# A change to a kernel

A Trainium2 kernel in raw Bass. Each change is traced through the code before it is run; then its result is given, and at the end why.

## The inputs

The reference program's inputs, by name, type and shape:

~~~text
x: float32 [12500, 128]
src: int32 [200000]
dst: int32 [200000]
edge_attr_64: float32 [200000, 64]
L0_gnn_W1: float32 [256, 128]
L0_gnn_b1: float32 [128]
L0_gnn_W2: float32 [128, 1]
L0_gnn_b2: float32 [1]
L0_gnn_Wl: float32 [128, 128]
L0_gnn_bl: float32 [128]
L1_gnn_W1: float32 [320, 128]
L1_gnn_b1: float32 [128]
L1_gnn_ln_g: float32 [128]
L1_gnn_ln_b: float32 [128]
L1_gnn_W2: float32 [128, 128]
L1_gnn_b2: float32 [128]
L1_gnn_gate_w: float32 [64, 1]
L1_gnn_gate_b: float32 [1]
L1_gnn_W_ih: float32 [384, 128]
L1_gnn_b_ih: float32 [384]
L1_gnn_W_hh: float32 [384, 128]
L1_gnn_b_hh: float32 [384]
~~~

## The kernel

This version passes the check below. Parts that the changes do not touch are left out, as marked.

~~~python
from contextlib import ExitStack, contextmanager
import concourse.bass as bass
from concourse import mybir
from concourse.alu_op_type import AluOpType as ALU
ACT = mybir.ActivationFunctionType
F32 = mybir.dt.float32
BF16 = mybir.dt.bfloat16
I32 = mybir.dt.int32
I16 = mybir.dt.int16
P = 128
N = 12500
E = 200000
D = 128
DE = 64
TILES = -(-N // P)
LASTROWS = N - (TILES - 1) * P
CHUNKS = -(-E // P)
BLOCKS = -(-(CHUNKS + TILES - 1) // P)
STEPS = BLOCKS * P
G = 8
R = 4
GROUPS = STEPS // G
BODIES = GROUPS // R
ROW = 2048
KEYROWS = ROW
EP = 125
EC = E // EP
# ... lines 28 to 33 stand in the diff
        ap, engines=(engine,), min_val=0, max_val=most,
        skip_runtime_bounds_check_because="the schedule bounds them")
    return values
# ... lines 37 to 39 left out
    def sem(name):
        held.append(nc.alloc_semaphore(name))
        return held[-1]
# ... lines 43 to 82 left out
    sb = lambda name, shape, dt: ctx.enter_context(nc.sbuf_tensor(name, shape, dt))
    sem = s.sem
# ... lines 85 to 96 left out
    w_in, zeroed, chain = sem("weights_in"), sem("w_zeroed"), sem("w_chain")
    turned, copied, folded, rows_done = sem("w_turned"), sem("w_copied"), sem("w_folded"), sem("rows_done")
# ... lines 99 to 193 left out
    plan, total, at = [], 2, 0
# ... lines 195 to 198 left out
        total, at = total + adds, left
    return plan
def sorted_at():
    _, before, adds, _, left = sort_plan()[-1]
# ... lines 203 to 209 left out
    turned = 0
    for n, (e, before, adds, at, left) in enumerate(sort_plan()):
# ... lines 212 to 244 left out
    turned = 0
    for e, before, adds, at, left in sort_plan():
# ... lines 247 to 258 left out
    turned = 0
    for e, before, adds, at, left in sort_plan():
# ... lines 261 to 267 left out
def prepare_stage(nc, s, ins):
    with ExitStack() as ctx:
        sb = lambda name, shape, dt: ctx.enter_context(nc.sbuf_tensor(name, shape, dt))
        sem = s.sem
# ... lines 272 to 274 left out
        dkey = sb("dkey", [P, EC], I32)
        dst_next = sb("dst_next", [P, EC], I32)
        padkey = sb("padkey", [P, P], I32)
# ... lines 278 to 282 left out
        turn = ctx.enter_context(nc.psum_tensor("turn", [P, 16, P], F32))
        xtp = ctx.enter_context(nc.psum_tensor("xtp", [P, 2, 4, P], F32))
        abp = ctx.enter_context(nc.psum_tensor("abp", [P, 2, 2, 2 * D], F32))
        load_weights, store_weights, turn_weights, fold_weights, clear_weights, beside = weights_work(
            nc, s, ins, ctx, turn)
        edges_in, w_in, x_pad = sem("edges_in"), sem("w_in"), sem("x_pad")
        x_in = [sem(f"x_in{i}") for i in range(4)]
        sort_dve, sort_turn, sort_evac = sem("sort_dve"), sem("sort_turn"), sem("sort_evac")
        dkey_made, keys_out = sem("dkey_made"), sem("keys_out")
# ... lines 292 to 295 left out
        NG = TILES // 2
# ... lines 297 to 299 left out
        with nc.Block() as block:
            @block.sync
            def _(sp):
# ... lines 303 to 324 left out
                load_weights(sp)
# ... lines 326 to 341 stand in the diff
                        load_x(i + 4)
# ... lines 343 to 353 left out
                sp.wait_ge(sort_dve, done)
# ... lines 355 to 361 stand in the diff
                nc.gpsimd.memset(xs[:, (NG - 1) % 4, 1, :], 0.0).then_inc(x_pad, 1)
# ... lines 363 to 438 left out
def regroup_stage(nc, s, ins):
    with ExitStack() as ctx:
        sb = lambda name, shape, dt: ctx.enter_context(nc.sbuf_tensor(name, shape, dt))
        sem = s.sem
# ... lines 443 to 445 left out
        edge, key, features = sb("edge_idx", [P, 1], I32), sb("edge_key_rows", [P, 1], I32), sb("ef_rows", [P, DE], F32)
        turn = ctx.enter_context(nc.psum_tensor("turn_again", [P, 16, P], F32))
# ... lines 448 to 451 left out
        order_out, edge_in, fetched, moved = sem("order_out"), sem("edge_in"), sem("fetched"), sem("moved")
# ... lines 453 to 457 left out
        with nc.Block() as block:
            @block.sync
            def _(sp):
                with sp.If(unsorted(sp, mybir.EngineType.SP)):
# ... lines 462 to 471 left out
                    with sp.Fori(0, CHUNKS - 1) as c:
# ... lines 473 to 476 left out
                        sp.dma_start(s.grouped_features[bass.ds(c * P, P), :], features[:, :]).then_inc(moved, 16)
                        sp.wait_ge(moved, c * 32 + 32)
# ... lines 479 to 485 stand in the diff
            def _(pool):
                with pool.If(unsorted(pool, mybir.EngineType.Pool)):
# ... lines 488 to 532 left out
def schedule_stage(nc, s):
    LAYERS = (0, 1)
    OFFSET = 2048
    with ExitStack() as ctx:
        def sb(name, shape, dt):
            return [ctx.enter_context(nc.sbuf_tensor(f"{name}_{l}", shape, dt)) for l in LAYERS]
        def sem(name):
            return [s.sem(f"{name}_{l}") for l in LAYERS]
        lastkey, ends_i = sb("lastkey", [P, BLOCKS], I32), sb("ends_i", [P, BLOCKS], I32)
        ends, ended = sb("ends", [P, BLOCKS], F32), sb("ended", [P, BLOCKS, TILES + 1], BF16)
        cnt, size, key, last_step, first_step, rank, offset = (
            sb(n, [TILES, w], F32) for n, w in (("cnt", 2), ("size", 1), ("key", 1), ("last_step", 1),
                                                ("first_step", 1), ("rank", 1), ("offset", 1)))
        offset_i, offset_parts = sb("offset_i", [TILES, 1], I32), sb("offset_parts", [TILES, 2], I32)
        key_sq, size_sq, size_row = (sb(n, [TILES, TILES], F32) for n in ("key_sq", "size_sq", "size_row"))
        before, smaller = sb("before", [TILES, TILES], F32), sb("smaller", [TILES, TILES], F32)
# ... lines 549 to 553 left out
        tile_i, order_i = sb("tile_i", [BLOCKS, P], I16), sb("order_i", [1, TILES], I16)
        columns = sb("columns_sb", [P, GROUPS, 2, G], I32)
# ... lines 556 to 561 stand in the diff
        place_in_bank, few_tiles = sb("place_in_bank_sb", [BLOCKS, 16, G], I16), sb("few_tiles_sb", [BLOCKS, 16, 3], I16)
# ... lines 563 to 567 left out
        few = [ctx.enter_context(nc.psum_tensor(f"few_{l}", [P, 512], F32)) for l in LAYERS]
# ... lines 569 to 572 left out
        chunk_turned = few[1][0:BLOCKS, 128:128 + P]
        tile_turned = [few[l][0:BLOCKS, 256:256 + P] for l in LAYERS]
        turned = ctx.enter_context(nc.psum_tensor("keys_turned", [P, 2, 4, P], F32))
# ... lines 576 to 578 left out
        chunk_made, rows_in, tiles_made, made, stored = (
            sem("chunk_made"), sem("rows_in"), sem("tiles_made"), sem("made"), sem("stored"))
        order_made = sem("order_made")
        setup, chunk_copied, chunk_up, edges_made = (
            s.sem("sched_setup"), s.sem("chunk_copied"), s.sem("chunk_up"), s.sem("edges_made"))
# ... lines 584 to 587 left out
        with nc.Block() as block:
            @block.sync
            def _(sp):
                for l, keys in enumerate((s.keys0, s.keys1)):
                    view = keys[0:STEPS, :].rearrange("(p j) e -> p j e", j=BLOCKS)[:, :, P - 1:P]
                    with nc.allow_non_contiguous_dma(reason="one key of each chunk"):
                        sp.dma_start(lastkey[l][:, :].rearrange("p (j a) -> p j a", a=1), view).then_inc(last_in[l], 16)
# ... lines 595 to 600 stand in the diff
                    sp.wait_ge(tiles_made[l], 1)
                    sp.dma_start(s.tile_of[l].rearrange("a (b p) -> (a b) p", p=P), tile_i[l][:, :]).then_inc(stored[l], 16)
# ... lines 603 to 608 left out
                for l in LAYERS:
                    sp.wait_ge(made[l], 1 + len(widths))
                    sp.dma_start(s.columns[l][:, :, :, :], columns[l][:, :, :, :]).then_inc(stored[l], 16)
                    sp.wait_ge(rows_made[l], 2)
# ... lines 613 to 619 stand in the diff
                    pool.wait_ge(chunk_made[l], 1)
                    for b in range(BLOCKS):
# ... lines 622 to 672 left out
            def _(dve):
# ... lines 674 to 750 left out
                for l in LAYERS:
# ... lines 752 to 779 left out
                    dve.tensor_scalar(few_tiles[l][:, :, 2:3], most[l][:, :, :], -1.0, float(TILES + 1),
                                      ALU.mult, ALU.add).then_inc(sides[l], 1)
                for l in LAYERS:
# ... lines 783 to 790 stand in the diff
                        dve.tensor_copy(stepkey[l][:, b * P:e * P],
                                        turned[:, n % 2].rearrange("p k e -> p (k e)")[:, 0:(e - b) * P]
# ... lines 793 to 817 left out
PAIRS = TILES // 2
START0, START1 = 19, 18
# ... lines 820 to 826 stand in the diff
            steps(o * R + q, q, o, most=most)
            nodes(o * R + q, q, o)
    body(0)
    with engine.Fori(1, 4) as o:
        for q in range(R):
            steps(o * R + q, q, o, early=True)
    for o in range(4, THREE // R + 2):
        body(o)
    with engine.Fori(THREE // R + 2, TWO // R) as o:
# ... lines 836 to 843 stand in the diff
def most_tiles(g, most):
    if isinstance(g, int):
        return 0 if g < THREE else 3 if g < TWO else 2
    return most
def pair_at(start, q, o, phase):
# ... lines 849 to 853 left out
# ... lines 854 to 859 stand in the diff
    return not isinstance(g, int) or g >= n
def layer0_stage(nc, s, ins):
    W = D + 1
    LAST = START0 + 4 * (PAIRS - 1) + 15
    with ExitStack() as ctx:
        sb = lambda name, shape, dt: ctx.enter_context(nc.sbuf_tensor(name, shape, dt))
        ps = lambda name, shape, dt: ctx.enter_context(nc.psum_tensor(name, shape, dt))
        sem = s.sem
# ... lines 868 to 879 left out
# ... lines 880 to 885 stand in the diff
        slot = [(k // 3, (k % 3) * W) for k in range(G)]
        w_in, zeroed, steps_in = sem("w2_in"), sem("zeroed"), sem("steps_in")
# ... lines 888 to 890 left out
        hotT_made, pre_made, pre_used, dotted = sem("hotT_made"), sem("pre_made"), sem("pre_used"), sem("dotted")
        sig_made, mask_made, hotw_made = sem("sig_made"), sem("mask_made"), sem("hotw_made")
        scattered, added = sem("scattered_up"), sem("added")
        issue, act_go, sp_go, dve_go = sem("issue"), sem("act_go"), sem("sp_go"), sem("dve_go")
        tile_order = sb("order_row", [1, TILES], I16)
        step_rows = sb("step_rows0", [2, STEPS], I16)
# ... lines 897 to 901 left out
        sums, half, den, has_edges, ka, kx = (
            sb(n, [P, 2, 1], F32) for n in ("sums", "half", "den", "has_edges", "ka", "kx"))
# ... lines 904 to 923 left out
        with nc.Block() as block:
            @block.sync
            def _(sp):
# ... lines 927 to 930 left out
                def load_spread(g, q):
                    row = s.place_rows[0].rearrange("s e -> (s e)").rearrange("(a n) -> a n", a=1)
                    sp.dma_start(spread[q][:, :], row[:, bass.ds(g * (G * P), G * P)].to_broadcast([P, G * P])
                                 ).then_inc(spread_in[q], 16)
# ... lines 935 to 960 left out
                with nc.allow_non_contiguous_dma(reason="a row for every partition"):
                    sp.dma_start(w2[:, :], ins["L0_gnn_W2"].rearrange("d a -> a d").to_broadcast([P, D])
                                 ).then_inc(w_in, 16)
                    sp.dma_start(b2[:, :], ins["L0_gnn_b2"].rearrange("(a d) -> a d", a=1).to_broadcast([P, 1])
                                 ).then_inc(w_in, 16)
                sp.dma_start(wl[:, :], ins["L0_gnn_Wl"]).then_inc(w_in, 16)
# ... lines 967 to 972 stand in the diff
                    sp.wait_ge(hotT_made, (o - 1) * R + q + 1)
                    sp.sem_inc(sp_go, 1)
                    load_spread(g, q)
                    sp.wait_ge(hotw_made, (o - 1) * (2 * R) + 2 * q + 2)
                    sp.sem_inc(sp_go, 1)
# ... lines 978 to 983 stand in the diff
# ... lines 984 to 1004 left out
                    if i is not None:
# ... lines 1006 to 1012 stand in the diff
# ... lines 1013 to 1036 left out
            def _(pe):
# ... lines 1038 to 1040 left out
                def steps(g, q, o, early=False, most=0):
                    if has(g, 0):
                        par = q % 2
                        tiles = load_values(nc, mybir.EngineType.PE, tile_of[0:1, bass.ds(g * G, G)], TILES - 1)
                    folds = most_tiles(g - 1, most) if has(g, 1) else 0
# ... lines 1046 to 1051 stand in the diff
                                pe.wait_ge(pre_used, g * 2 + half - 1)
                            for k in range(4 * half, 4 * half + 4):
# ... lines 1054 to 1059 stand in the diff
                        for k in range(G):
                            if k % 4 == 0:
                                pe.wait_ge(hotw_made, g * 2 + k // 4 - 1)
                            there = out[:, v % 2, 0:W] if k == 0 else out[:, v % 2, bass.ds(places[k], W)]
                            last = nc.tensor.matmul(there, hotw[v % 2][:, k, :], bx[v][:, k, D:D + W],
                                                    start=(k == 0), stop=(k == G - 1))
                        last.then_inc(scattered, 3)
                    elif has(g, 1):
                        v = (q - 1) % R
                        for k in range(G):
                            bank, at = slot[k]
                            if k % 4 == 0:
                                pe.wait_ge(hotw_made, g * 2 + k // 4 - 1)
                            if used(g, 2) and at == 0:
                                pe.wait_ge(added, (g - 2) * G + min(k + 3, G))
                            last = nc.tensor.matmul(out[:, bank, at:at + W], hotw[v % 2][:, k, :],
                                                    bx[v][:, k, D:D + W], start=True, stop=True)
                            if k in (2, 5, 7):
                                last.then_inc(scattered, 1)
# ... lines 1079 to 1111 left out
            def _(act):
# ... lines 1113 to 1115 left out
                def steps(g, q, o, early=False, most=0):
                    par, other = q % 2, 1 - q % 2
                    if has(g, 0):
                        act.wait_ge(spread_in[q], o * 16 + 16)
                        if used(g, 1):
                            act.wait_ge(hotT_made, g)
                        act.sem_inc(act_go, 1)
                        nc.scalar.activation(off[:, :], spread[q][:, :], ACT.Square,
                                             bias=s.minus_part[:, 0:1]).then_inc(off_made, 1)
                        act.wait_ge(off_made, g + 1)
                        if used(g, 2):
                            act.wait_ge(pre_made, g * 2 - 2)
# ... lines 1128 to 1133 stand in the diff
                            act.wait_ge(mask_made, g - 2)
                        act.sem_inc(act_go, 1)
                        nc.scalar.activation(sig[:, other, :], logit[:, other, :], ACT.Sigmoid,
                                             bias=b2[:, 0:1]).then_inc(sig_made, 1)
                        act.wait_ge(sig_made, g)
                        if used(g, 3):
                            act.wait_ge(hotw_made, g * 2 - 4)
# ... lines 1141 to 1146 stand in the diff
                        tiles = tile_pair(mybir.EngineType.Activation, i)
# ... lines 1148 to 1333 left out
def layer1_stage(nc, s, ins, result):
    W = D + 1
    LAST = START1 + 4 * (PAIRS - 1) + 17
    with ExitStack() as ctx:
# ... lines 1338 to 1354 stand in the diff
        sq = sb("sq", [P, 4, D], BF16)
        off, off_made = sb("off1", [P, G * P], F32), sem("off1_made")
        ss, lnv, rstd = (sb(n, [P, 2, G], F32) for n in ("ss", "lnv", "rstd1"))
# ... lines 1358 to 1364 stand in the diff
        cols_in = [sem(f"cols1_in{q}") for q in range(R)]
# ... lines 1366 to 1372 stand in the diff
        scaled, z_made = sem("z_scaled"), sem("z_made")
        scattered, added = sem("scattered1_up"), sem("added1")
        fixed = out[:, 2:3, 0:3 * D].rearrange("p a d -> p (a d)")
        fixed_made = sem("fixed1_made")
        issue, act_go, sp_go, dve_go = sem("issue1"), sem("act_go1"), sem("sp_go1"), sem("dve_go1")
# ... lines 1378 to 1383 left out
        sums, aggT, xT = ([sb(f"{n}{t}", [P, P], F32) for t in range(2)] for n in ("sums", "aggT", "xT"))
# ... lines 1385 to 1393 left out
        sums_made, T_made, T_evac, gru_made, gru_read = (
            sem("sums_made"), sem("T_made"), sem("T_evac"), sem("gru_made"), sem("gru_read"))
        gates_up, new_made, t1_made, t2_made, wx_made = (
            sem("gates_up"), sem("new_made"), sem("t1_made"), sem("t2_made"), sem("wx_made"))
# ... lines 1398 to 1403 stand in the diff
            r = i * 2 + t
            return load_values(nc, engine, tile_order[0:1, bass.ds(r, 1)], TILES - 2)[0]
        def tile_at(start, q, o, phase):
            for t in range(2):
                i = pair_at(start, q, o, phase + 2 * t)
                if i is not None:
                    return i, t
            return None, 0
        with nc.Block() as block:
            @block.sync
            def _(sp):
# ... lines 1415 to 1418 left out
                def load_spread(g, q):
                    row = s.place_rows[1].rearrange("s e -> (s e)").rearrange("(a n) -> a n", a=1)
                    sp.dma_start(spread[q % 2][:, :], row[:, bass.ds(g * (G * P), G * P)].to_broadcast([P, G * P])
                                 ).then_inc(spread_in[q % 2], 16)
                for q in range(R):
# ... lines 1424 to 1429 stand in the diff
                for q in range(2):
                    load_spread(q, q)
                row = lambda name, n: ins[name].rearrange("(a d) -> a d", a=1).to_broadcast([P, n])
                sp.dma_start(ln_g[:, :], row("L1_gnn_ln_g", D)).then_inc(w_in, 16)
# ... lines 1434 to 1453 stand in the diff
                    i, t = tile_at(START1, q, o, 2)
# ... lines 1455 to 1469 left out
                    if i is not None:
# ... lines 1471 to 1473 left out
                        for t in range(2):
                            if isinstance(tiles[t], int):
                                sp.dma_start(result[(TILES - 1) * P:N, :],
# ... lines 1477 to 1494 stand in the diff
                        sp.wait_ge(hotw_made, (o - 1) * (2 * R) + 2 * q + 2)
                        sp.sem_inc(sp_go, 1)
# ... lines 1497 to 1508 stand in the diff
                pool.wait_ge(zeroed, 1)
# ... lines 1510 to 1522 left out
                with pool.Fori(1, BODIES) as o:
                    for q in range(R):
                        pool.wait_ge(cols_in[q], o * 16 + 16)
                        pool.wait_ge(pre_used, (o - 1) * (3 * R) + 3 * q + 3)
                        pool.sem_inc(issue, 1)
# ... lines 1528 to 1535 stand in the diff
                def turn_sums(q, o):
# ... lines 1537 to 1569 stand in the diff
                    folds = most_tiles(g - 3, most) if has(g, 3) else 0
# ... lines 1571 to 1612 left out
# ... lines 1613 to 1627 stand in the diff
                        act.sem_inc(act_go, 1)
# ... lines 1629 to 1642 left out
                    if i is not None and not early:
                        act.wait_ge(T_made, i * 2 + t + 1)
# ... lines 1645 to 1651 stand in the diff
                                act.wait_ge(ss_made, g * 2 - 2 + half)
                            act.sem_inc(act_go, 1)
# ... lines 1654 to 1667 left out
                def nodes(g, q, o):
# ... lines 1669 to 1695 left out
                    if i is not None:
# ... lines 1697 to 1704 left out
                        act.sem_inc(act_go, 1)
                        nc.scalar.activation(g_rstd[:, :], g_lnv[:, :], ACT.Exp, scale=-0.5).then_inc(g_rstd_made, 1)
# ... lines 1707 to 1718 stand in the diff
                dve.wait_ge(zeroed, R + 3)
# ... lines 1720 to 1861 left out
def program(nc, ins, out):
    with ExitStack() as ctx:
        s = Shared()
        sb = lambda name, shape, dt: ctx.enter_context(nc.sbuf_tensor(name, shape, dt))
        sem = lambda name: ctx.enter_context(nc.semaphore(name))
        s.lane, s.minus_part, s.one = sb("lane", [P, P], F32), sb("minus_part", [P, 1], F32), sb("one", [P, 1], F32)
        s.ident_b, s.ident_f = sb("ident_b", [P, P], BF16), sb("ident_f", [P, P], F32)
        s.ones_f = sb("ones_f", [1, P], F32)
        s.tile_of = [nc.dram_tensor(f"tile_of{l}", (1, STEPS), I16).ap() for l in range(2)]
        s.place_in_bank = [nc.dram_tensor(f"place_in_bank{l}", (1, STEPS), I16).ap() for l in range(2)]
# ... lines 1872 to 1877 stand in the diff
        s.keys0 = nc.dram_tensor("keys0", (KEYROWS, P), I32).ap()
        s.keys1 = nc.dram_tensor("keys1", (STEPS, P), I32).ap()
        s.falls, s.unsorted = sb("falls", [P, 1], F32), sb("unsorted", [1, 1], I32)
        s.edge_key = nc.dram_tensor("edge_key", (E, 1), I32).ap()
        s.order = nc.dram_tensor("order", (KEYROWS * P, 1), I32).ap()
        s.grouped_features = nc.dram_tensor("grouped_features", (E, DE), F32).ap()
# ... lines 1884 to 1888 left out
        s.w1cd, s.w1e = sb("w1cd", [P, 2 * D], F32), sb("w1e", [DE, D], F32)
# ... lines 1890 to 1906 left out
        with ExitStack() as late:
            s.acc = late.enter_context(nc.sbuf_tensor("acc", [P, TILES + 2, D + 1], F32))
# ... lines 1909 to 1927 left out
~~~

## The check

Each version is built for the chip and then run in the instruction-level simulator with its race detector on. The run must end, and the outputs must be finite and agree with the reference within bounds. A version can fail by a data race, a semaphore race, a deadlock, NaN or inf, wrong values, a read of memory that it has not written, or a refusal by the build. The simulator fills memory that was never written with NaN and refuses most reads of bytes that still belong to an earlier tile.

## Change 1, to the kernel above

~~~diff
--- before.py
+++ after.py
@@ -28,6 +28,12 @@
 BASE = 1 << 28
 LOW = (1 << 14) - 1
 PAD = BASE | (LOW << 14)
+TURNED = 1280
+EF_GROUPS = -(-E // TURNED)
+EF_COLUMNS = (EF_GROUPS - 1) * TURNED + TURNED
+LAST_CHUNK = EF_COLUMNS // P - 1
+EF_REST = E - (EF_GROUPS - 1) * TURNED
+assert EF_REST % 5 == 0 and EF_REST <= TURNED // 2 and (CHUNKS - 1 + G) * P <= EF_COLUMNS
 assert N <= LOW and EP * EC == E and BODIES * R * G == STEPS and E % P == 64
 def load_values(nc, engine, ap, most):
     _, values = nc.values_load_multi_w_load_instructions(
@@ -326,16 +332,8 @@
                 sp.dma_start(s.bx[0:N, D:2 * D], ins["x"][:, :]).then_inc(x_copied, 16)
                 sp.wait_ge(dkey_made, 2)
                 flat = s.keys1.rearrange("r e -> (r e)")
-                whole = (E // P) * P
-                cut = whole - (EP - 1) * EC
-                sp.dma_start(flat[0:(EP - 1) * EC].rearrange("(p c) -> p c", c=EC),
-                             dkey[0:EP - 1, :]).then_inc(keys_out, 16)
-                sp.dma_start(flat[(EP - 1) * EC:whole].rearrange("(a c) -> a c", a=1),
-                             dkey[EP - 1:EP, 0:cut]).then_inc(keys_out, 16)
-                sp.dma_start(flat[whole:whole + 64].rearrange("(a c) -> a c", a=1),
-                             padkey[0:1, 0:64]).then_inc(keys_out, 16)
-                sp.dma_start(flat[whole + 64:whole + P].rearrange("(a c) -> a c", a=1),
-                             dkey[EP - 1:EP, cut:EC]).then_inc(keys_out, 16)
+                sp.dma_start(flat[0:E].rearrange("(p c) -> p c", c=EC), dkey[0:EP, :]).then_inc(keys_out, 16)
+                sp.dma_start(flat[E:E + 64].rearrange("(a c) -> a c", a=1), padkey[0:1, 0:64]).then_inc(keys_out, 16)
                 sp.dma_start(s.keys1[CHUNKS:STEPS, :], padkey[0:STEPS - CHUNKS, :]).then_inc(keys_out, 16)
                 for i in range(NG):
                     if i + 4 < NG:
@@ -355,7 +353,7 @@
                 sp.dma_start(s.keys0.rearrange("(p c) e -> p (c e)", p=P),
                              keys[left].bitcast(I32)[:, :]).then_inc(keys_out, 16)
                 sp.wait_ge(x_copied, 16)
-                sp.wait_ge(keys_out, 16 * 6)
+                sp.wait_ge(keys_out, 16 * 4)
             @block.gpsimd
             def _(pool):
                 pool.wait_ge(xT_made, NG - 4)
@@ -479,7 +477,7 @@
                         sp.sem_inc(go_sp, 1)
                     sp.dma_start(edge[:, :], s.order[E - P:E, :]).then_inc(edge_in, 16)
                     sp.wait_ge(fetched, CHUNKS * 32)
-                    sp.dma_start(flat[CHUNKS * P - 64:CHUNKS * P, :], key[64:P, :]).then_inc(moved, 16)
+                    sp.dma_start(flat[E - 64:E, :], key[64:P, :]).then_inc(moved, 16)
                     sp.dma_start(s.grouped_features[E - P:E, :], features[:, :]).then_inc(moved, 16)
                     sp.wait_ge(moved, CHUNKS * 32)
             @block.gpsimd
@@ -556,6 +554,9 @@
         one = lambda name, shape, dt: ctx.enter_context(nc.sbuf_tensor(name, shape, dt))
         side_rows = one("side_rows", [P, BLOCKS, P], I32)
         edge_i, chunk_x = one("edge_i", [BLOCKS, P], I16), one("chunk_x", [P, BLOCKS], F32)
+        chunk_row, in_last = one("chunk_row", [BLOCKS, 16, G], F32), one("in_last", [BLOCKS, 16, G], F32)
+        lasts, start = one("lasts", [BLOCKS, 16, 1], F32), one("start", [BLOCKS, 16, 1], F32)
+        pieces, parts_made = one("pieces_sb", [BLOCKS, 16, 3], I16), s.sem("parts_made")
         tile_x, ne, eq = sb("tile_x", [P, BLOCKS], F32), sb("ne", [BLOCKS, 16, G], F32), sb("eq", [BLOCKS, 16, G], F32)
         by_group, rank_in, mid, mids = (sb(n, [BLOCKS, 16, G], F32) for n in ("by_group", "rank_in", "mid", "mids"))
         second, most = sb("second", [BLOCKS, 16, 1], F32), sb("most", [BLOCKS, 16, 1], F32)
@@ -595,6 +596,9 @@
                 for l in LAYERS:
                     sp.wait_ge(order_made[l], 1)
                     sp.dma_start(s.tile_order[l][:, :], order_i[l][:, :]).then_inc(stored[l], 16)
+                sp.wait_ge(parts_made, 6)
+                sp.dma_start(s.pieces.rearrange("a (b n) -> (a b) n", b=BLOCKS),
+                             pieces.rearrange("b g k -> b (g k)")).then_inc(stored[1], 16)
                 sp.wait_ge(edges_made, 1)
                 sp.dma_start(s.edge_of.rearrange("a (b p) -> (a b) p", p=P), edge_i[:, :]).then_inc(stored[1], 16)
                 for l in LAYERS:
@@ -613,7 +617,7 @@
                     sp.dma_start(s.place_rows[l].rearrange("(b p) e -> p b e", p=P),
                                  place_rows[l][:, :, :]).then_inc(stored[l], 16)
                 for l in LAYERS:
-                    sp.wait_ge(stored[l], 16 * (6 + l))
+                    sp.wait_ge(stored[l], 16 * (6 + 2 * l))
             @block.gpsimd
             def _(pool):
                 for l, keys in enumerate((s.keys0, s.keys1)):
@@ -783,8 +787,22 @@
                     dve.wait_ge(counted_up[l], 1)
                     if l == 0:
                         dve.wait_ge(chunk_up, 1)
-                        dve.tensor_scalar(edge_i[:, :], chunk_turned, 2.0, float((E - P) // 64),
-                                          ALU.mult, ALU.min).then_inc(edges_made, 1)
+                        dve.tensor_scalar(edge_i[:, :], chunk_turned, float(LAST_CHUNK), None,
+                                          ALU.min).then_inc(edges_made, 1)
+                        dve.tensor_copy(chunk_row[:, :, :],
+                                        chunk_turned.rearrange("b (g k) -> b g k", k=G)).then_inc(parts_made, 1)
+                        dve.tensor_tensor(in_last[:, :, :], ne[1][:, :, :], mid[1][:, :, :], ALU.add).then_inc(parts_made, 1)
+                        dve.wait_ge(parts_made, 2)
+                        dve.reduce_sum(lasts[:, :, :], in_last[:, :, :], axis=mybir.AxisListType.X).then_inc(parts_made, 1)
+                        dve.tensor_scalar(pieces[:, :, 0:1], chunk_row[:, :, 0:1], float(CHUNKS - 1), None, ALU.min)
+                        dve.wait_ge(parts_made, 3)
+                        dve.scalar_tensor_tensor(start[:, :, :], lasts[:, :, :], -1.0, chunk_row[:, :, G - 1:G],
+                                                 ALU.mult, ALU.add).then_inc(parts_made, 1)
+                        dve.tensor_scalar(pieces[:, :, 2:3], lasts[:, :, :], -1.0, float(G),
+                                          ALU.mult, ALU.add).then_inc(parts_made, 1)
+                        dve.wait_ge(parts_made, 4)
+                        dve.tensor_scalar(pieces[:, :, 1:2], start[:, :, :], 1.0, float(CHUNKS - 1),
+                                          ALU.add, ALU.min).then_inc(parts_made, 1)
                     for n, (b, e) in enumerate(quads):
                         n += l * len(quads)
                         dve.wait_ge(turned_up, n + 1)
@@ -820,7 +838,7 @@
 FILL = 9
 THREE, TWO = 40, 76
 assert THREE % R == 0 and THREE * G > 3 * TILES and TWO % R == 0 and TWO * G > 6 * (TILES - 1)
-assert TILES % 2 == 0
+assert TILES % 2 == 0 and THREE + 4 + EF_GROUPS + 4 <= GROUPS and 2 * R + THREE + 4 + EF_GROUPS >= GROUPS
 def loop_slots(engine, steps, nodes, last):
     def body(o, most=0):
         for q in range(R):
@@ -836,8 +854,10 @@
         body(o, 3)
     for o in range(TWO // R, TWO // R + 2):
         body(o)
-    with engine.Fori(TWO // R + 2, BODIES) as o:
+    with engine.Fori(TWO // R + 2, BODIES - 2) as o:
         body(o, 2)
+    for o in range(BODIES - 2, BODIES):
+        body(o)
     for g in range(GROUPS, last + 1):
         steps(g, g % R, g // R)
         nodes(g, g % R, g // R)
@@ -854,6 +874,11 @@
     return i
 def later(i, n):
     return not isinstance(i, int) or i >= n
+def ef_group(g, back, most):
+    i = g - (THREE + 4) - back
+    if isinstance(g, int):
+        return i if 0 <= i < EF_GROUPS else None
+    return i if most else None
 def has(g, back):
     return not isinstance(g, int) or 0 <= g - back < GROUPS
 def used(g, n):
@@ -880,6 +905,12 @@
         tiny = sb("tiny", [P, 1], F32)
         pre = ps("pre", [P, G, D], F32)
         out = ps("scattered", [P, 3, 512], F32)
+        ef = [sb(f"turn{q}", [P, 5, 2, DE], F32) for q in range(R)]
+        efT = [sb(f"turned{i}", [P, TURNED // 2], F32) for i in range(2)]
+        ef_in = [sem(f"turn_in{q}") for q in range(R)]
+        ef_turned, ef_evac = sem("turned"), sem("turned_copied")
+        ef_out = [sem(f"turned_out{i}") for i in range(2)]
+        ef_ps = out[:, 2, :]
         fixed = ps("fixed", [P, 2, D], F32)
         lane, weight = fixed[:, 0, :], fixed[:, 1, :]
         fixed_made = sem("fixed_made")
@@ -967,6 +998,27 @@
                 sp.dma_start(bias[:, :, :].rearrange("p a d -> p (a d)"),
                              s.plain_rows[:, 0:2 * D].to_broadcast([P, 2 * D])).then_inc(w_in, 16)
                 sp.wait_ge(steps_in, 64)
+                def load_features(g, q, most, features):
+                    i = ef_group(g, 0, most)
+                    if i is None:
+                        return
+                    if not isinstance(i, int) or i >= R:
+                        sp.wait_ge(ef_turned, i * 2 - 6)
+                        sp.sem_inc(sp_go, 1)
+                    if isinstance(i, int) and i == EF_GROUPS - 1:
+                        sp.dma_start(ef[q][0:EF_REST // 5, :, 0, :],
+                                     features[E - EF_REST:E, :].rearrange("(p j) f -> p j f", j=5)).then_inc(ef_in[q], 16)
+                    else:
+                        sp.dma_start(ef[q][:, :, :, :], features[bass.ds(i * TURNED, TURNED), :].rearrange(
+                            "(a p j) f -> p j a f", a=2, j=5)).then_inc(ef_in[q], 16)
+                def store_features(g, q, most):
+                    i = ef_group(g, 4, most)
+                    if i is not None:
+                        sp.wait_ge(ef_evac, i * 2 + 2)
+                        sp.sem_inc(sp_go, 1)
+                        for half in range(2):
+                            sp.dma_start(s.efT[:, bass.ds(i * TURNED + half * (TURNED // 2), TURNED // 2)],
+                                         efT[q % 2][half * DE:half * DE + DE, :]).then_inc(ef_out[q % 2], 16)
                 def steps(g, q, o, early=False, most=0):
                     if not has(g, 0) or not used(g, R):
                         return
@@ -978,6 +1030,12 @@
                     sp.wait_ge(rows_in[q], o * (16 * G))
                     sp.sem_inc(sp_go, 1)
                     load_cols(g, q)
+                def run(features):
+                    def steps_features(g, q, o, early=False, most=0):
+                        steps(g, q, o, early, most)
+                        load_features(g, q, most, features)
+                        store_features(g, q, most)
+                    loop_slots(sp, steps_features, nodes, LAST)
                 def nodes(g, q, o):
                     i = pair_at(START0, q, o, 2)
                     if i is not None:
@@ -1006,7 +1064,13 @@
                         sp.wait_ge(c_made, i + 1)
                         sp.sem_inc(sp_go, 1)
                         store_tiles(i, s.c, c, c_out)
-                loop_slots(sp, steps, nodes, LAST)
+                regrouped = load_values(nc, mybir.EngineType.SP, s.unsorted[0:1, 0:1], 1)[0]
+                with sp.If(regrouped):
+                    run(s.grouped_features)
+                with sp.Else():
+                    run(ins["edge_attr_64"])
+                for n in range(2):
+                    sp.wait_ge(ef_out[n], 32 * ((EF_GROUPS + 1 - n) // 2))
                 sp.wait_ge(x1_out, 32 * PAIRS)
                 sp.wait_ge(c_out, 32 * PAIRS)
                 sp.wait_ge(x1T_out, 32 * PAIRS)
@@ -1046,6 +1110,11 @@
                     if folds:
                         places = load_values(nc, mybir.EngineType.PE, in_bank[0:1, bass.ds((g - 1) * G, G)], 2 * W)
                     if has(g, 0):
+                        i = ef_group(g, 3, most)
+                        if i is not None:
+                            pe.wait_ge(ef_evac, i * 2 + 1)
+                            nc.tensor.transpose(ef_ps[:, 0:P], ef[(q - 3) % R][:, 4, :, :].rearrange("p a f -> p (a f)"),
+                                                s.ident_f[:, :]).then_inc(ef_turned, 1)
                         pe.wait_ge(hotT_made, g + 1)
                         for half in range(2):
                             if used(g, 1):
@@ -1054,6 +1123,18 @@
                                 last = nc.tensor.matmul(pre[:, k, :], hotT[par][:, k * P:(k + 1) * P],
                                                         s.near[:, bass.ds(tiles[k], 1), :], start=True, stop=True)
                             last.then_inc(pre_made, 1)
+                        i = ef_group(g, 2, most)
+                        if i is not None:
+                            pe.wait_ge(ef_in[(q - 2) % R], (o - (11 if q >= 2 else 12)) * 16 + 16)
+                            if not isinstance(i, int) or i >= 1:
+                                pe.wait_ge(ef_evac, i * 2)
+                            else:
+                                pe.wait_ge(added, THREE * G)
+                            for j in range(4):
+                                last = nc.tensor.transpose(ef_ps[:, j * P:j * P + P],
+                                                           ef[(q - 2) % R][:, j, :, :].rearrange("p a f -> p (a f)"),
+                                                           s.ident_f[:, :])
+                            last.then_inc(ef_turned, 1)
                     if folds:
                         v = (q - 1) % R
                         pe.wait_ge(added, max(g - 2, THREE) * G if isinstance(g, int) else g * G - 2 * G)
@@ -1128,6 +1209,12 @@
                         act.sem_inc(act_go, 1)
                         nc.scalar.activation(hotT[par][:, :], off[:, :], ACT.Relu, bias=s.one[:, 0:1],
                                              scale=-1.0).then_inc(hotT_made, 1)
+                        i = ef_group(g, 3, most)
+                        if i is not None:
+                            act.wait_ge(ef_turned, i * 2 + 2)
+                            act.sem_inc(act_go, 1)
+                            nc.scalar.copy(efT[other].rearrange("f (p j) -> f j p", j=5)[:, 4:5, :],
+                                           ef_ps[:, 0:P].rearrange("f (j p) -> f j p", j=1)).then_inc(ef_evac, 1)
                     if has(g, 1):
                         act.wait_ge(dotted, g)
                         if used(g, 3):
@@ -1141,6 +1228,14 @@
                         act.sem_inc(act_go, 1)
                         nc.scalar.activation(mask[:, other, :], sig[:, other, :], ACT.Identity,
                                              bias=tiny[:, 0:1]).then_inc(mask_made, 1)
+                        i = ef_group(g, 2, most)
+                        if i is not None:
+                            act.wait_ge(ef_turned, i * 2 + 1)
+                            if not isinstance(i, int) or i >= 2:
+                                act.wait_ge(ef_out[par], (o * 2 + q // 2 - (THREE + 6) // 2) * 32)
+                            act.sem_inc(act_go, 1)
+                            nc.scalar.copy(efT[par].rearrange("f (p j) -> f j p", j=5)[:, 0:4, :],
+                                           ef_ps.rearrange("f (j p) -> f j p", j=4)).then_inc(ef_evac, 1)
                 def nodes(g, q, o):
                     i = pair_at(START0, q, o, 1)
                     if i is not None:
@@ -1338,17 +1433,16 @@
         sb = lambda name, shape, dt: ctx.enter_context(nc.sbuf_tensor(name, shape, dt))
         ps = lambda name, shape, dt: ctx.enter_context(nc.psum_tensor(name, shape, dt))
         sem = s.sem
-        step_rows = sb("step_rows1", [3, STEPS], I16)
+        step_rows, pieces = sb("step_rows1", [3, STEPS], I16), sb("pieces1", [1, 3 * GROUPS], I16)
         tile_of, edge_of, in_bank = step_rows[0:1, :], step_rows[1:2, :], step_rows[2:3, :]
         few_tiles = sb("few_tiles1", [1, 3 * GROUPS], I16)
         tile_order = sb("order_row1", [1, TILES], I16)
         cols = [sb(f"cols1_{q}", [P, 2, G], I32) for q in range(R)]
         spread = [sb(f"spread1_{q}", [P, G * P], BF16) for q in range(2)]
         crows = [sb(f"crows{q}", [P, G, W], F32) for q in range(R)]
-        ef = [sb(f"ef{q}", [P, G, DE], F32) for q in range(R)]
+        efT = [sb(f"efT1_{q}", [DE, (2 * G - 1) * P], F32) for q in range(2)]
         hotT = [sb(f"hotT1_{i}", [P, G * P], F32) for i in range(2)]
-        efT = [sb(f"efT{i}", [P, G // 2, P], F32) for i in range(2)]
-        w1e2 = sb("w1e2", [P, 2, W], F32)
+        w1e = sb("w1e_gate", [DE, W], F32)
         hotw = [sb(f"hotw1_{i}", [P, G, P], F32) for i in range(2)]
         h = [sb(f"h1_{i}", [P, G, W], F32) for i in range(2)]
         z = [sb(f"z{i}", [P, G, W], F32) for i in range(2)]
@@ -1358,7 +1452,7 @@
         eg, eg1, gate = (sb(n, [P, 2, G], F32) for n in ("eg", "eg1", "gate"))
         ln_g, neg_b, gb, eps = (
             sb(n, [P, w], F32) for n, w in (("ln_g", D), ("neg_b", D), ("neg_gate_b", 1), ("eps1", 1)))
-        efT_ps = ps("efT_ps", [P, G // 2, P], F32)
+        sums_ps = ps("sums_ps", [P, 512], F32)
         pre = ps("pre1", [P, 3, 512], F32)
         out = ps("scattered1", [P, 3, 512], F32)
         w_in, zeroed, steps_in, negated = sem("w1_in"), sem("zeroed1"), sem("steps1_in"), sem("negated")
@@ -1366,7 +1460,7 @@
         spread_in = [sem(f"spread1_in{q}") for q in range(2)]
         rows_in = [sem(f"c_in{q}") for q in range(R)]
         ef_in = [sem(f"ef_in{q}") for q in range(R)]
-        hotT_made, ef_turned, efT_made = sem("hotT1_made"), sem("ef_turned"), sem("efT_made")
+        hotT_made = sem("hotT1_made")
         pre_made, pre_used, gate_read = sem("pre1_made"), sem("pre1_used"), sem("gate_read")
         ss_made, ln_made, rstd_made = sem("ss_made"), sem("ln_made"), sem("rstd1_made")
         eg1_made, gates_made, hotw_made = sem("eg1_made"), sem("gates_made"), sem("hotw1_made")
@@ -1398,6 +1492,7 @@
         kept_made, y_made, stats_up, var_up, g_ln_made, g_rstd_made, o_made = (
             sem("kept_made"), sem("gy_made"), sem("g_stats"), sem("g_var"), sem("g_ln_made"), sem("g_rstd_made"),
             sem("o_made"))
+        ef_before = TWO // R * (16 * G - 32)
         def one_tile(engine, i, t):
             if isinstance(i, int) and i == PAIRS - 1 and t == 1:
                 return TILES - 1
@@ -1424,6 +1519,7 @@
                     load_cols(q, q)
                 sp.dma_start(tile_of, s.tile_of[1][:, :]).then_inc(steps_in, 16)
                 sp.dma_start(edge_of, s.edge_of[:, :]).then_inc(steps_in, 16)
+                sp.dma_start(pieces[:, :], s.pieces[:, :]).then_inc(steps_in, 16)
                 sp.dma_start(tile_order[:, :], s.tile_order[1][:, :]).then_inc(steps_in, 16)
                 sp.dma_start(in_bank, s.place_in_bank[1][:, :]).then_inc(steps_in, 16)
                 sp.dma_start(few_tiles[:, :], s.few_tiles[1][:, :]).then_inc(steps_in, 16)
@@ -1434,20 +1530,28 @@
                 sp.dma_start(neg_b[:, :], row("L1_gnn_ln_b", D)).then_inc(w_in, 16)
                 sp.dma_start(gb[:, :], row("L1_gnn_gate_b", 1)).then_inc(w_in, 16)
                 sp.wait_ge(zeroed, 1)
-                for half in range(2):
-                    there = slice(half * DE, (half + 1) * DE)
-                    sp.dma_start(w1e2[there, half, 0:D], s.w1e[:, :]).then_inc(w_in, 16)
-                    sp.dma_start(w1e2[there, half, D:W], ins["L1_gnn_gate_w"]).then_inc(w_in, 16)
+                sp.dma_start(w1e[:, 0:D], s.w1e[:, :]).then_inc(w_in, 16)
+                sp.dma_start(w1e[:, D:W], ins["L1_gnn_gate_w"]).then_inc(w_in, 16)
                 sp.dma_start(wfold[:, :], s.wfold[:, :]).then_inc(w_in, 16)
                 sp.dma_start(whh[:, :], s.whh[:, :]).then_inc(w_in, 16)
                 sp.dma_start(bias[:, :], s.row_parts[:, 4 * D:8 * D]).then_inc(w_in, 16)
                 sp.dma_start(fold_row[:, :], s.plain_rows[:, 2 * D:6 * D].to_broadcast([P, 4 * D])).then_inc(w_in, 16)
-                sp.wait_ge(steps_in, 80)
-                def load_features(g, q, features):
-                    edges = load_values(nc, mybir.EngineType.SP, edge_of[0:1, bass.ds(g * G, G)], (E - P) // 64)
+                sp.wait_ge(steps_in, 96)
+                def load_features(g, q):
+                    steps_at = load_values(nc, mybir.EngineType.SP, edge_of[0:1, bass.ds(g * G, G)], LAST_CHUNK)
                     for k in range(G):
-                        sp.dma_start(ef[q][:, k, :],
-                                     features[bass.ds(edges[k] * 64, P), :]).then_inc(ef_in[q], 16)
+                        sp.dma_start(efT[q % 2][:, k * P:k * P + P],
+                                     s.efT[:, bass.ds(steps_at[k] * P, P)]).then_inc(ef_in[q], 16)
+                def load_first_piece(g, q):
+                    at = load_values(nc, mybir.EngineType.SP, pieces[0:1, bass.ds(g * 3, 1)], CHUNKS - 1)[0]
+                    sp.dma_start(efT[q % 2][:, 0:G * P], s.efT[:, bass.ds(at * P, G * P)]).then_inc(ef_in[q], 16)
+                def load_last_piece(g, q, o):
+                    sp.wait_ge(ef_in[q], o * 32 + ef_before + 16)
+                    sp.sem_inc(sp_go, 1)
+                    at = load_values(nc, mybir.EngineType.SP, pieces[0:1, bass.ds(g * 3 + 1, 1)], CHUNKS - 1)[0]
+                    there = load_values(nc, mybir.EngineType.SP, pieces[0:1, bass.ds(g * 3 + 2, 1)], G)[0]
+                    sp.dma_start(efT[q % 2][:, bass.ds(there * P, (G - 1) * P)],
+                                 s.efT[:, bass.ds(at * P, (G - 1) * P)]).then_inc(ef_in[q], 16)
                 def rows_at(table, tile):
                     return table[tile * P:tile * P + P, :] if isinstance(tile, int) else table[bass.ds(tile * P, P), :]
                 def nodes(g, q, o):
@@ -1477,18 +1581,15 @@
                                              o_rows[0:LASTROWS, t, :]).then_inc(o_out, 16)
                             else:
                                 sp.dma_start(rows_at(result, tiles[t]), o_rows[:, t, :]).then_inc(o_out, 16)
-                def load_all(features):
-                    for q in range(R):
-                        load_features(q, q, features)
-                    for q in range(2, R):
-                        sp.wait_ge(hotT_made, q - 1)
-                        load_spread(q, q)
-                    def steps(g, q, o, early=False, most=0):
-                        if not has(g, 0) or not used(g, R):
-                            return
-                        sp.wait_ge(ef_turned, (o - 1) * R + q + 1)
-                        sp.sem_inc(sp_go, 1)
-                        load_features(g, q, features)
+                for q in range(2):
+                    load_features(q, q)
+                for q in range(2, R):
+                    sp.wait_ge(hotT_made, q - 1)
+                    load_spread(q, q)
+                def steps(g, q, o, early=False, most=0):
+                    if has(g, 1) and (g > TWO if isinstance(g, int) else most == 2):
+                        load_last_piece(g - 1, (q - 1) % R, o - 1 if q == 0 else o)
+                    if has(g, 0) and used(g, R):
                         sp.wait_ge(hotT_made, (o - 1) * R + q + 3)
                         sp.sem_inc(sp_go, 1)
                         load_spread(g, q)
@@ -1497,12 +1598,14 @@
                         sp.wait_ge(rows_in[q], o * (16 * G))
                         sp.sem_inc(sp_go, 1)
                         load_cols(g, q)
-                    loop_slots(sp, steps, nodes, LAST)
-                regrouped = load_values(nc, mybir.EngineType.SP, s.unsorted[0:1, 0:1], 1)[0]
-                with sp.If(regrouped):
-                    load_all(s.grouped_features)
-                with sp.Else():
-                    load_all(ins["edge_attr_64"])
+                    if has(g, 0) and used(g, 2):
+                        sp.wait_ge(pre_made, (o - 1) * (3 * R) + 3 * q + 9)
+                        sp.sem_inc(sp_go, 1)
+                        if most_tiles(g, most) == 2:
+                            load_first_piece(g, q)
+                        else:
+                            load_features(g, q)
+                loop_slots(sp, steps, nodes, LAST)
                 sp.wait_ge(o_out, 32 * PAIRS)
             @block.gpsimd
             def _(pool):
@@ -1528,8 +1631,8 @@
                         gather(q)
             @block.tensor
             def _(pe):
-                pe.wait_ge(steps_in, 80)
-                pe.wait_ge(w_in, 16 * 11)
+                pe.wait_ge(steps_in, 96)
+                pe.wait_ge(w_in, 16 * 9)
                 pe.wait_ge(zeroed, R + 3)
                 pe.wait_ge(added, 1)
                 pe.wait_ge(ones_made, 1)
@@ -1537,33 +1640,24 @@
                     i, t = tile_at(START1, q, o, 2)
                     if i is not None:
                         pe.wait_ge(sums_made, i * 2 + t + 1)
-                        pe.wait_ge(efT_made, min(o * R + q + 1, GROUPS) if isinstance(o, int) else o * R + q + 1)
-                        nc.tensor.transpose(efT_ps[:, 0, :], sums[t][:, :], s.ident_f[:, :]).then_inc(T_made, 1)
+                        nc.tensor.transpose(sums_ps[:, 0:P], sums[t][:, :], s.ident_f[:, :]).then_inc(T_made, 1)
                 def steps(g, q, o, early=False, most=0):
-                    if has(g, 0):
-                        pe.wait_ge(ef_in[q], o * (16 * G) + 16 * G)
-                        if used(g, 1):
-                            pe.wait_ge(efT_made, g)
-                        i, t = tile_at(START1, (q - 1) % R, o - (1 if q == 0 else 0), 2)
-                        if i is not None and not early:
-                            pe.wait_ge(T_evac, i * 2 + t + 1)
-                        for k in range(G // 2):
-                            last = nc.tensor.transpose(efT_ps[:, k, :],
-                                                       ef[q][:, 2 * k:2 * k + 2, :].rearrange("p a d -> p (a d)"),
-                                                       s.ident_f[:, :])
-                        last.then_inc(ef_turned, 1)
                     if has(g, 1):
                         par = (q - 1) % 2
                         tiles = load_values(nc, mybir.EngineType.PE, tile_of[0:1, bass.ds((g - 1) * G, G)], TILES - 1)
-                        pe.wait_ge(efT_made, g)
+                        p1, o1 = (q - 1) % R, o - 1 if q == 0 else o
+                        if most_tiles(g - 1, most) == 2:
+                            pe.wait_ge(ef_in[p1], o1 * 32 + ef_before + 32)
+                        else:
+                            pe.wait_ge(ef_in[p1], o1 * (16 * G) + 16 * G)
                         pe.wait_ge(hotT_made, g)
                         for b, (first, end) in enumerate(thirds):
                             if used(g, 2):
                                 pe.wait_ge(pre_used, g * 3 + b - 5)
                             for k in range(first, end):
                                 at = slot[k][1]
-                                nc.tensor.matmul(pre[:, b, at:at + W], efT[par][:, k // 2, :],
-                                                 w1e2[:, k % 2, :], start=True, stop=False)
+                                nc.tensor.matmul(pre[:, b, at:at + W], efT[p1 % 2][:, k * P:k * P + P],
+                                                 w1e[:, :], start=True, stop=False)
                                 last = nc.tensor.matmul(pre[:, b, at:at + D], hotT[par][:, k * P:(k + 1) * P],
                                                         s.near[:, bass.ds(tiles[k], 1), :], start=False, stop=True)
                             last.then_inc(pre_made, 1)
@@ -1613,15 +1707,10 @@
             def _(act):
                 act.preload_act_table_set("natural_log_exp_and_others")
                 act.wait_ge(negated, 2)
-                act.wait_ge(steps_in, 80)
+                act.wait_ge(steps_in, 96)
                 def steps(g, q, o, early=False, most=0):
                     par, other = q % 2, 1 - q % 2
                     if has(g, 0):
-                        act.wait_ge(ef_turned, g + 1)
-                        if used(g, 2):
-                            act.wait_ge(pre_used, g * 3 - 3)
-                        act.sem_inc(act_go, 1)
-                        nc.scalar.copy(efT[par][:, :, :], efT_ps[:, :, :]).then_inc(efT_made, 1)
                         act.wait_ge(spread_in[q % 2], o * (16 * R // 2) + 16 * (q // 2) + 16)
                         if used(g, 1):
                             act.wait_ge(hotT_made, g)
@@ -1645,7 +1734,7 @@
                         if later(i, 1):
                             act.wait_ge(gru_made, i * 2 + t - 1)
                         act.sem_inc(act_go, 1)
-                        nc.scalar.copy(aggT[t][:, :], efT_ps[:, 0, :]).then_inc(T_evac, 1)
+                        nc.scalar.copy(aggT[t][:, :], sums_ps[:, 0:P]).then_inc(T_evac, 1)
                     if has(g, 1):
                         for half in range(2):
                             if used(g, 2) or half:
@@ -1707,12 +1796,12 @@
                 loop_slots(act, steps, nodes, LAST)
             @block.vector
             def _(dve):
-                dve.memset(w1e2[:, :, :], 0.0).then_inc(zeroed, 1)
+                dve.memset(w1e[:, :], 0.0).then_inc(zeroed, 1)
                 dve.memset(eps[:, :], 1e-5)
                 dve.memset(ones[:, :], 1.0).then_inc(ones_made, 1)
                 dve.memset(acc[:, :, 0:W], 0.0).then_inc(added, 1)
-                dve.wait_ge(w_in, 16 * 11)
-                dve.wait_ge(steps_in, 80)
+                dve.wait_ge(w_in, 16 * 9)
+                dve.wait_ge(steps_in, 96)
                 dve.tensor_scalar(neg_b[:, :], neg_b[:, :], -1.0, None, ALU.mult).then_inc(negated, 1)
                 dve.tensor_scalar(gb[:, :], gb[:, :], -1.0, None, ALU.mult).then_inc(negated, 1)
                 dve.wait_ge(negated, 2)
@@ -1872,6 +1961,8 @@
         s.few_tiles = [nc.dram_tensor(f"few_tiles_row{l}", (1, 3 * GROUPS), I16).ap() for l in range(2)]
         s.tile_order = [nc.dram_tensor(f"tile_order{l}", (1, TILES), I16).ap() for l in range(2)]
         s.edge_of = nc.dram_tensor("edge_of", (1, STEPS), I16).ap()
+        s.pieces = nc.dram_tensor("pieces_row", (1, 3 * GROUPS), I16).ap()
+        s.efT = nc.dram_tensor("features_turned", (DE, EF_COLUMNS), F32).ap()
         s.columns = [nc.dram_tensor(f"columns{l}", (P, GROUPS, 2, G), I32).ap() for l in range(2)]
         s.place_rows = [nc.dram_tensor(f"place_rows{l}", (STEPS, P), BF16).ap() for l in range(2)]
         s.const_i, s.const_f = sem("const_i"), sem("const_f")
~~~

### Trace

**Step 1. The hunks.**
- Constants: TURNED=1280, EF_GROUPS=157, EF_COLUMNS=200960, LAST_CHUNK=1569, EF_REST=320.
- prepare: the `keys1` padding moves to the end; `keys_out` wait 6→4 DMAs.
- regroup: last 64 keys go to `flat[E-64:E]`.
- schedule: `chunk_row`, `in_last`, `lasts`, `start`, `pieces`, `parts_made`; a new store; `edge_i` clamp; stored wait 6+2l.
- loop_slots: last two bodies static; `ef_group`.
- layer0: `ef`, `efT`, `ef_ps` = bank 2 of `out`, `ef_in`, `ef_turned`, `ef_evac`, `ef_out`; work added on SP, PE and ACT; the SP loop sits in If/Else.
- layer1: the transpose path is removed; `efT` [64, 1920] ×2, `w1e`, `sums_ps`, `pieces1`; counts w_in 11→9, steps_in 80→96.
- program: DRAM `pieces`, `efT`.

**Step 2. Sizes.** CHUNKS=1563, BLOCKS=13, STEPS=1664, GROUPS=208, BODIES=52. Asserts: 320%5=0; 1570·128=200960 ≤ 200960; 44+157+4=205 ≤ 208; 8+44+157=209 ≥ 208. All hold.

**Step 3. Keys.** E=1562·128+64. `flat[0:E]` takes 125 rows of 1600, `flat[E:E+64]` the pads, rows 1563 onward the rest: no gap. Two plus one plus the `keys0` store makes 4. In regroup, chunks 0..1561 end at 199936 = E-64, and `key[64:P]` is exactly that tail. Does a pad as last key of chunk 1562 upset the schedule? `keys0` is sorted with its pads at the end, so its chunk 1562 ends in pads as well, and both layers are read by the same `lastkey` loop. The count loop itself is left out.

**Step 4. Pieces on DVE.** Increments: copy 1, in_last 2, wait 2, reduce 3, wait 3, start 4, column 2 5, wait 4, column 1 6. Each read sits behind its producer's count, and SP waits 6. `chunk_turned` is PSUM, one tensor input per instruction. 624=13·48 matches 16·3. `ne[1]` and `mid[1]` are presumably filled in the preceding loop over both layers, which is left out. Whether PE writes bank `few[1]` soon after `edges_made` is not printed either.

**Step 5. Meaning of a piece.** For lasts=3: there=5, at=chunk[7]-2, so columns 5..7 hold the last tile's chunks. For lasts=0: there=8, the copy fills 8..14 of the 15 slots and nobody reads it. Highest source chunk: 1562+8=1570, the end of `s.efT`. From group 76 tiles have at least 7 steps, so no third tile fits. The clamp to 1562 touches only a part that begins beyond the real chunks.

**Step 6. Layer 0 loads.** i=g-44; g=44 gives i=0 in the static body 11; dynamic bodies 12..18 (most 3) and 21..49 (most 2) reach i=155 at g=199; i=156 is static at g=200. Early bodies have most=0 and give None. Refill of `ef[q]` waits 2i-6, which is both turns of group i-4 (2(i-4)+2). The last load fills 64 partitions of half 0; the rest holds group 152's finite data, so no unwritten byte is read. The columns beyond E meet pad keys.

**Step 7. PE and ACT on bank 2.** First turn of i at slot i+46 gives count 2i+1; second at i+47 gives 2i+2. PE's second turn waits evac 2i+1; the first turn of i waits evac 2i. ACT evacuates at the same slots with the same counts. i=0 waits added 320, i.e. groups 0..39, the last using slots 6 and 7 in bank 2; later scatters go to `out[:, v % 2]`. PE and ACT never hold the bank together on the printed lines. PE `ef_in`: g=46, o=11, q=2 gives 16; g=48, q=0, o=12 gives 16 on slot 2: i=2, correct.

**Step 8. efT of layer 0.** Count `g//2-23` = i//2 stores of that parity, 32 each: store i-2 has landed. SP stores i at slot i+48, needing evac 2i+2 from slot i+47. ACT at slot g needs SP's slot g store, which needs only ACT slot g-1. SP's load at slot g needs a turn from PE slot g-1. No cycle. Final counts 79 and 78 sum to 157. Column i·1280+a·640+5p+j agrees in load, turn, copy and store.

**Step 9. Layer 1 loads.** `pre_made` wait at g: 3(g-4)+9=3(g-1), so group g-2 has been read before `efT[g%2]` is overwritten; g=2 gives 3. `ef_in` base: 19·128+(o-19)·32 = 32o+1824. First piece +16, last +32. At g=76 `most_tiles` is 2 and the last piece is issued at g=77; at g=208 it is issued for 207. The last piece waits for the first, so overlapping writes are ordered. SP slot g waits for PE slot g-1, whose last piece SP issued at slot g-1: no cycle.

**Step 10. Counts and operands.** w_in: 3+2+4=9. steps_in: six loads, 96. `w1e` [64,129] is zeroed before its DMAs; both matmul operands have 64 partitions. The start=True/False pairs run to completion one after the other within the bank.

**Step 11. Removed waits.** Did PE's T_evac wait guard `sums_ps`? The old wait stood under has(g,0); from slot 208 to LAST=227 old `turn_sums` ran without it and still passed, so another order exists, in left-out node code. ACT's removed `pre_used` 3g-3 also covered `hotT[par]` against PE's read of g-2. Layer 0 has its own `pre_made` wait there; layer 1's lines at that place are left out. ACT's slot g-1 also works on group g-2 after `ss_made`, which comes after part of that group's pre. Not decidable further on the printed lines.

**Step 12. Space.** Layer 1: about +17124−13320 = +3804 bytes per partition; layer 0: +15360. Neither total can be formed. PSUM bank counts stay the same.

**Step 13. Weighing.** No printed line gives a fault. The riskiest new access is ACT and PE sharing bank 2 of `out`, closed by PE's `ef_evac` waits and ACT's `ef_turned` waits. What remains is the removed `pre_used` wait, a possible race over `hotT`. The forecast is a pass.

Verdict before the run: it passes the check (chance of passing: 73 in 100).

### Result

The version passed the check. It also gave the right result on a Trainium2 chip.

## Why change 1 passed

A near version failed with a semaphore race:

~~~text
SemaphoreRace: Activation (I-19563) waits for semaphore $109 turned_out >= 32, which can be met by SP (I-8517) (incremented it to 16), SP (I-8522) (incremented it to 32) and also by SP (I-8603) (incremented it to 48), SP (I-8608) (incremented it to 64): on hardware the wait may pass after either.
~~~

From that version to this one:

~~~diff
--- before.py
+++ after.py
@@ -909,5 +909,6 @@
         efT = [sb(f"turned{i}", [P, TURNED // 2], F32) for i in range(2)]
         ef_in = [sem(f"turn_in{q}") for q in range(R)]
-        ef_turned, ef_evac, ef_out = sem("turned"), sem("turned_copied"), sem("turned_out")
+        ef_turned, ef_evac = sem("turned"), sem("turned_copied")
+        ef_out = [sem(f"turned_out{i}") for i in range(2)]
         ef_ps = out[:, 2, :]
         fixed = ps("fixed", [P, 2, D], F32)
@@ -1018,5 +1019,5 @@
                         for half in range(2):
                             sp.dma_start(s.efT[:, bass.ds(i * TURNED + half * (TURNED // 2), TURNED // 2)],
-                                         efT[q % 2][half * DE:half * DE + DE, :]).then_inc(ef_out, 16)
+                                         efT[q % 2][half * DE:half * DE + DE, :]).then_inc(ef_out[q % 2], 16)
                 def steps(g, q, o, early=False, most=0):
                     if not has(g, 0) or not used(g, R):
@@ -1069,5 +1070,6 @@
                 with sp.Else():
                     run(ins["edge_attr_64"])
-                sp.wait_ge(ef_out, 32 * EF_GROUPS)
+                for n in range(2):
+                    sp.wait_ge(ef_out[n], 32 * ((EF_GROUPS + 1 - n) // 2))
                 sp.wait_ge(x1_out, 32 * PAIRS)
                 sp.wait_ge(c_out, 32 * PAIRS)
@@ -1231,5 +1233,5 @@
                             act.wait_ge(ef_turned, i * 2 + 1)
                             if not isinstance(i, int) or i >= 2:
-                                act.wait_ge(ef_out, i * 32 - 32)
+                                act.wait_ge(ef_out[par], (o * 2 + q // 2 - (THREE + 6) // 2) * 32)
                             act.sem_inc(act_go, 1)
                             nc.scalar.copy(efT[par].rearrange("f (p j) -> f j p", j=5)[:, 0:4, :],
~~~

It could most easily have broken at ACT's reuse of `efT[par]` in layer 0. There the first copy of group i must follow both stores of group i-2. Each store group adds 2·16 = 32, and the stores of i-1 may already be in flight: ACT makes the second copy of i-1 in the same slot, before this wait, and `store_features` waits for nothing but that count.

With one `ef_out`, the wait for 32 at i=2 could be filled by increments of both groups. The message says so: 16 and 32, "and also" 48 and 64. The Trainium skill's page on DMA states the rule: two DMAs in flight that share a semaphore can pass a wait before the earlier one has landed, so each in-flight slot needs its own.

`ef_out[q % 2]` gives each buffer its own count. SP stores i at slot i+48 and ACT waits at slot i+46, so both use the parity of i. At g=48 the wait is (24+0-23)·32 = 32, exactly group 0's stores. The next store on that semaphore is group 2's, and it needs the evacuation that stands behind this very wait, so no later increment can meet it. The final waits, 79·32 and 78·32, cover 157 groups. That rule, the message and the passing run agree; the chip run gave the right result.

The trace in hindsight. The forecast was right. Step 8 decided it: i//2 stores of one parity, so store i-2 has landed. It never asked which other stores could fill the count, though, and step 13 named bank 2 as the main risk.

Step 4's "Each read sits behind its producer's count" holds for the Vector reads but is false for SP's read of `pieces`: the write of `pieces[:, :, 0:1]` carries no increment. The six counts are the copy, the sum, the reduce, `start`, column 2 and column 1, so SP's wait for 6 covers column 0 only through later Vector instructions on a strict FIFO queue.

Steps 3, 4 and 11 left the count loop, `ne[1]`, `mid[1]`, `few[1]`, `sums_ps` and `hotT` to left-out lines. The pass shows no fault the check finds there, and step 12's space fits.

To carry over. When a change stores from alternating buffers by DMA, check for each reuse wait whether the next buffer's store can already be in flight on the same semaphore, ordered neither after the wait nor after the stores it counts; a correct total is not enough there, and a count for each buffer cures it.
